# A change to a kernel

A Trainium2 kernel in raw Bass. Each change is traced through the code before it is run; then its result is given, and at the end why.

## The inputs

The reference program's inputs, by name, type and shape:

~~~text
x: float32 [32, 256, 128]
adj: float32 [32, 256, 256]
L0_gnn_w_se: float32 [3, 128]
L0_gnn_b_se: float32 [3]
L0_gnn_conv1_w: float32 [128, 128, 1]
L0_gnn_bn1_g: float32 [128]
L0_gnn_bn1_b: float32 [128]
L0_gnn_bn1_m: float32 [128]
L0_gnn_bn1_v: float32 [128]
L0_gnn_conv2_w: float32 [128, 128, 17]
L0_gnn_bn2_g: float32 [128]
L0_gnn_bn2_b: float32 [128]
L0_gnn_bn2_m: float32 [128]
L0_gnn_bn2_v: float32 [128]
L0_gnn_w_msg: float32 [128, 128]
L0_gnn_b_msg: float32 [128]
L0_gnn_w_ih: float32 [384, 256]
L0_gnn_b_ih: float32 [384]
L0_gnn_w_hh: float32 [384, 128]
L0_gnn_b_hh: float32 [384]
L1_gnn_eps: float32 [1]
L1_gnn_W1: float32 [128, 256]
L1_gnn_b1: float32 [256]
L1_gnn_W2: float32 [256, 128]
L1_gnn_b2: float32 [128]
~~~

## The kernel

This version passes the check below. Parts that the changes do not touch are left out, as marked.

~~~python
import concourse.bass as bass
from concourse import mybir
from contextlib import ExitStack
F32 = mybir.dt.float32
F32R = mybir.dt.float32r
ALU = mybir.AluOpType
ACT = mybir.ActivationFunctionType
BN_EPS = 1e-5
LN_EPS = 1e-5
def build_program(nc, x, adj, w_se, b_se, conv1_w, bn1_g, bn1_b, bn1_m, bn1_v, conv2_w, bn2_g, bn2_b, bn2_m,
                  bn2_v, w_msg, b_msg, w_ih, b_ih, w_hh, b_hh, eps, W1, b1, W2, b2, out):
    B, N, D = x.shape
    HID = W1.shape[1]
    TAPS = conv2_w.shape[2]
    P = 128
    BP = 2
    PAIRS = B // BP
    QUADS = PAIRS // 2
    M = N // 2
    T = BP * N
    TILES = T // P
    PAD = TAPS // 2
    J = N // 4
    JP = J + 5
    HP = 4 * JP
# ... lines 26 to 28 left out
    HALF = 4 * J
    AHEAD = 3
    RING, NAT_RING, T_RING = 4, 3, 5
    SQ = 32
# ... lines 33 to 52 left out
    GATE_R, GATE_Z, GATE_N = range(3)
# ... lines 54 to 57 left out
    BN1, BN2, BIH, BHH, B1 = 0, 4, 8, 11, 14
    VECS = 16
# ... lines 60 to 62 left out
    with ExitStack() as ctx:
        def sb(name, shape, dt=F32):
            return ctx.enter_context(nc.sbuf_tensor(name, shape, dt))
        def sem(name):
            return ctx.enter_context(nc.semaphore(name))
        ps = ctx.enter_context(nc.psum_tensor("ps", [P, 8, 512], F32))
        CV, A1, DA, DB, GR, GNH, GNI, GZ = range(8)
        ident = sb("ident", [P, P])
        conv1_nat = sb("conv1_nat", [P, D])
        late = sb("late", [P, D * TAPS])
# ... lines 73 to 79 left out
        cols = sb("cols", [P, VECS])
# ... lines 81 to 88 left out
        gin2 = sb("gin2", [P, 2, D])
# ... lines 90 to 96 left out
        b_rs = sb("b_rs", [P, 1])
        b_zs = sb("b_zs", [P, 1])
# ... lines 99 to 102 left out
        b2_row = sb("b2_row", [P, D])
        diag = sb("diag", [P, P])
        minus_half = sb("minus_half", [P, 2 * TILES])
        ln_eps = sb("ln_eps", [P, 2 * TILES])
# ... lines 107 to 109 left out
        xT = [sb(f"xT{k}", [P, T]) for k in range(T_RING)]
# ... lines 111 to 114 left out
        last_y2 = g1[:, 0:T].rearrange("c (t f) -> c t f", f=D)
# ... lines 116 to 132 left out
        hidden = sb("hidden", [P, 2, T])
# ... lines 134 to 141 left out
        r_t = sb("r_t", [P, T])
        z_t = sb("z_t", [P, T])
        ghn = sb("ghn", [P, T])
        u = sb("u", [P, T])
        n_t = sb("n_t", [P, T])
        d = sb("d", [P, T])
        yT = sb("yT", [P, T])
        st = sb("st", [P, 2 * TILES, 6])
        mean = sb("mean", [P, 2 * TILES])
        half = sb("half", [P, 2 * TILES])
        sq = sb("sq", [P, 2 * TILES])
        var = sb("var", [P, 2 * TILES])
# ... lines 154 to 159 stand in the diff
        h_hi = sb("h_hi", [P, T], F32R)
        h_lo = sb("h_lo", [P, T], F32R)
        h_plain = v_t[:].rearrange("c v j -> c (v j)")[:, 0:T]
        ident_zero = sem("ident_zero")
        ident_ready = sem("ident_ready")
# ... lines 165 to 200 left out
        out_free = [sem(f"out_free{k}") for k in range(2)]
# ... lines 202 to 210 left out
        r_done = sem("r_done")
        z_done = sem("z_done")
        n_done = sem("n_done")
        y_turned = sem("y_turned")
        agg_done = sem("agg_done")
        hidden0_done = sem("hidden0_done")
        hidden1_done = sem("hidden1_done")
        gin_done = sem("gin_done")
# ... lines 219 to 223 left out
        exp_ready = sem("exp_ready")
# ... lines 225 to 228 left out
        ghn_ready = sem("ghn_ready")
        r_tanh = sem("r_tanh")
        z_tanh = sem("z_tanh")
        n_ready = sem("n_ready")
        x1_ready = sem("x1_ready")
        h_hi_ready = sem("h_hi_ready")
        h_copied = sem("h_copied")
        hidden_ready = sem("hidden_ready")
        out_ready = sem("out_ready")
# ... lines 238 to 252 left out
        u_done = sem("u_done")
        w_ready = sem("w_ready")
        e_ready = sem("e_ready")
        y_ready = sem("y_ready")
        last_d_ready = sem("last_d_ready")
        ln_stats = sem("ln_stats")
        ln_sums = sem("ln_sums")
        ln_terms = sem("ln_terms")
# ... lines 261 to 266 stand in the diff
        lr_built = sem("lr_built")
        d_ready = sem("d_ready")
# ... lines 269 to 274 stand in the diff
        def tile_range(piece):
            return range(2 * piece[0], 2 * (piece[0] + piece[1]))
        def columns_of(piece):
            return slice(N * piece[0], N * (piece[0] + piece[1]))
        def y_bank(n, piece):
            if piece == WHOLE:
                return A1 if n == PAIRS - 1 else GR
            return (GR, CV)[piece[0]]
        def agg_bank(n, piece):
            if piece == WHOLE:
                return GNH if n == PAIRS - 1 else A1
            return (GNI, GZ)[piece[0]]
        def hidden_psum(piece, h):
            if piece == WHOLE:
                return ps[:, DA + h, :]
            return ps[:, ((GNH, GR), (DA, DB))[piece[0]][h], 0:N]
# ... lines 291 to 307 stand in the diff
        assert sum(n for _, _, n in WAVES) == BLOCKS
        def wave_of(block_):
            return 1 + max(n for n, (_, first, _) in enumerate(WAVES) if first <= block_)
        STEPS = 6
        POINT_BANK = {minus(0): CV, plus(0): GNI, minus(1): GNH, plus(1): CV, minus(2): GNI, plus(2): CV, INF: GNH}
        def conv1_bank(k):
            if k < AHEAD:
                return GNI if k == 0 else GR
            return CV if k % 2 == 0 else GNI
        def out_tile(i):
            return out_nat[i % 2]
        block = ctx.enter_context(nc.Block())
        @block.sync
        def _(sp):
            def load_x(k):
                if k >= NAT_RING:
                    sp.wait_ge(x_turned, k - NAT_RING + 1)
                for at in range(P // SQ):
                    dst = x_sq[k % NAT_RING][at * SQ:(at + 1) * SQ].rearrange("n (r c) -> n r c", c=SQ)
                    sp.dma_start(dst, x_squares[k, at]).then_inc(x_loaded[k % NAT_RING], 16)
            def load_adj(i):
                if i >= 2:
                    sp.wait_ge(adj_turned, i - 1)
                for k in range(P // SQ):
                    for b in range(BP):
                        dst = adj_sq[i % 2][k * SQ:(k + 1) * SQ, b].rearrange("n t (r c) -> n t r c", c=SQ)
                        sp.dma_start(dst, adj_squares[i, k, :, b]).then_inc(adj_loaded[i % 2], 16)
            def store(i):
                sp.wait_ge(out_ready, i + 1)
                sp.dma_start(out_pairs[i], out_tile(i)[:].rearrange("p (b t) d -> p b t d", b=BP))\
                    .then_inc(out_free[i % 2], 16)
            load_x(0)
            sp.dma_start(conv1_nat[:], conv1_w.rearrange("o i k -> o (i k)")).then_inc(conv1_loaded, 16)
            for k, vector in enumerate((bn1_v, bn1_g, bn1_b, bn1_m)):
                sp.dma_start(vecs[BN1 + k:BN1 + k + 1, :], vector.unsqueeze(0)).then_inc(vecs_loaded, 16)
            load_x(1)
            sp.dma_start(msg_nat[:], w_msg).then_inc(msg_loaded, 16)
            sp.dma_start(se_nat[:], w_se).then_inc(msg_loaded, 16)
            load_x(2)
            sp.dma_start(hh_nat[:], w_hh.rearrange("(g o) i -> o g i", g=3)).then_inc(hh_loaded, 16)
            load_adj(0)
            sp.dma_start(ih_nat[:], w_ih.rearrange("(g o) i -> o g i", g=3)).then_inc(ih_loaded, 16)
            sp.dma_start(gin1[:], W1).then_inc(gin_loaded, 16)
            sp.dma_start(gin2[:], W2.rearrange("(h p) d -> p h d", h=2)).then_inc(gin_loaded, 16)
# ... lines 352 to 354 left out
            for i in range(PAIRS):
                if i + AHEAD + NAT_RING < PAIRS:
                    load_x(i + AHEAD + NAT_RING)
                if i + 2 < PAIRS:
                    load_adj(i + 2)
# ... lines 360 to 367 stand in the diff
                sp.wait_ge(out_free[k], 16 * (QUADS + k))
        @block.gpsimd
        def _(pool):
            pool.memset(ident[:], 0.0).then_inc(ident_zero, 1)
# ... lines 372 to 377 left out
            pool.memset(ln_eps[:, LN1_SLOTS], 4 * LN_EPS)
# ... lines 379 to 382 left out
            pool.memset(minus_half[:], -0.5).then_inc(consts_ready, 1)
            for dst, vector in ((bse_row, b_se), (bmsg_row, b_msg), (b2_row, b2), (eps_col, eps)):
                pool.dma_start(dst[:], vector.partition_broadcast(P)).then_inc(rows_loaded, 16)
# ... lines 386 to 391 left out
            pool.tensor_tensor(bn_r[:], bn_t[:], minus_half[:, 0:2], ALU.pow).then_inc(bn_rsqrt, 1)
            pool.wait_ge(bn_ready, 1)
            pool.tensor_tensor(ls[:].rearrange("c p a -> c (p a)"), bn_scale[:, 1:2].to_broadcast([P, 6]),
                               lambdas[:].rearrange("c p a -> c (p a)"), ALU.mult).then_inc(ls_ready, 1)
            def build_lr(k):
                hi, lo = lr[:, :, 0:3], lr[:, :, 6:9]
                if k >= 1:
                    pool.wait_ge(lr_turned, k)
                pool.wait_ge(s_ready, k + 1)
                pool.tensor_tensor(s_sq[:], s_nat[:], s_nat[:], ALU.mult)
                pool.tensor_tensor(lr[:, :, 12:15], s_nat[:], s_nat[:], ALU.mult)
                pool.tensor_copy(hi, s_nat[:]).then_inc(s_hi_ready, 1)
                pool.wait_ge(s_hi_ready, k + 1)
                pool.tensor_tensor(lo, s_nat[:], hi.bitcast(F32), ALU.subtract)
                pool.tensor_tensor(lr[:, :, 15:18], s_sq[:], lr[:, :, 12:15].bitcast(F32),
                                   ALU.subtract).then_inc(s_lo_ready, 1)
                pool.tensor_copy(lr[:, :, 3:6], hi.bitcast(F32))
                for at in (0, 6):
                    pool.tensor_scalar(lr[:, :, S_PAD + at:S_PAD + at + 3], hi.bitcast(F32), -2.0, 0.0,
                                       ALU.mult, ALU.add)
                pool.wait_ge(s_lo_ready, k + 1)
                pool.tensor_tensor(lr[:, :, S_PAD + 18:S_PAD + 24], lr[:, :, 12:18].bitcast(F32),
                                   zeros[:], ALU.add)
                pool.tensor_copy(lr[:, :, 9:12], lo.bitcast(F32))
                for at in (3, 9):
                    ins = pool.tensor_scalar(lr[:, :, S_PAD + at:S_PAD + at + 3], lo.bitcast(F32), -2.0, 0.0,
                                             ALU.mult, ALU.add)
                ins.then_inc(lr_built, 1)
            def scale_shift(n, slots):
                pool.wait_ge(ln_terms, n)
                pool.tensor_tensor(neg_mean[:, slots], mean[:, slots], minus_half[:, slots], ALU.mult)
                pool.wait_ge(ln_var, n)
                pool.tensor_tensor(rstd[:, slots], var[:, slots], minus_half[:, slots], ALU.pow).then_inc(ln_rstd, 1)
# ... lines 425 to 435 stand in the diff
            pool.wait_ge(gin_loaded, 16 * 2)
# ... lines 437 to 460 stand in the diff
            for k, vector in enumerate((bn2_v, bn2_g, bn2_b, bn2_m)):
                act.dma_start(vecs[BN2 + k:BN2 + k + 1, :], vector.unsqueeze(0)).then_inc(vecs_loaded, 16)
            for at, vector in ((BIH, b_ih), (BHH, b_hh), (B1, b1)):
                n = vector.shape[0] // P
                act.dma_start(vecs[at:at + n, :], vector.rearrange("(k c) -> k c", k=n)).then_inc(vecs_loaded, 16)
            def copy_x(k):
                act.wait_ge(x_turned, k + 1)
                act.activation(x_hi[k % RING][:], xT[k % T_RING][:], ACT.Copy).then_inc(x_hi_ready, 1)
            def first_conv_out(k):
# ... lines 470 to 473 left out
                src = ps[:, conv1_bank(k), :].rearrange("c (b n) -> c b n", b=BP)
                dst = hs[:, at * HP:(at + BP) * HP].rearrange("c (b n) -> c b n", b=BP)[:, :, PAD:PAD + N]
                act.activation(dst, src, ACT.Relu, bias=bn_shift[:, 0:1], scale=bn_scale[:, 0:1])\
                    .then_inc(h1_ready, 1)
            def shift_x(k):
# ... lines 479 to 481 left out
                act.activation(yc[(k // 2) % 2][:, k % 2, :], xT[k % T_RING][:], ACT.Identity,
                               bias=bn_shift[:, 1:2]).then_inc(xs_ready, 1)
            def relu_msg(k):
# ... lines 485 to 487 left out
                act.activation(msg[k % 2][:], msg_pre[:], ACT.Relu).then_inc(msg_ready, 1)
# ... lines 489 to 514 left out
            def conv_first(i):
                act.wait_ge(conv_added, i // 2 + 1)
                if i >= 1:
                    act.wait_ge(z_done, i)
                act.activation(xc_hi[:], yc[(i // 2) % 2][:, i % 2, :], ACT.Relu).then_inc(xc_hi_ready, 1)
            def xn_first(i):
                act.wait_ge(xn_done, i + 1)
                act.activation(xn_hi[:], ps[:, GNI, :], ACT.Copy).then_inc(xn_hi_ready, 1)
            def gate_hidden(i):
                act.wait_ge(xgate_done, i + 1)
                act.activation(ghn[:], ps[:, GNH, :], ACT.Identity, bias=cols[:, BHH + GATE_N:BHH + GATE_N + 1])\
                    .then_inc(ghn_ready, 1)
            def reset_gate(i):
                act.wait_ge(r_done, i + 1)
                act.activation(r_t[:], ps[:, GR, :], ACT.Tanh, bias=b_rs[:], scale=0.5).then_inc(r_tanh, 1)
            def update_gate(i):
# ... lines 531 to 544 stand in the diff
            def agg_first(n):
                act.wait_ge(agg_done, n)
                act.activation(h_hi[:], ps[:, A1, :], ACT.Copy).then_inc(h_hi_ready, 1)
            def agg_copy(n, piece=WHOLE):
# ... lines 549 to 560 stand in the diff
                if i >= 2:
                    act.wait_ge(out_free[i % 2], 16 * (i // 2))
                for t in range(TILES):
                    ins = act.activation(out_tile(i)[:, t, :], y2[:, t, :], ACT.Identity,
                                         bias=shift[:, TILES + t:TILES + t + 1],
                                         scale=rstd[:, TILES + t:TILES + t + 1])
                ins.then_inc(out_ready, 1)
            def copy_wave(n):
                bank, first, blocks = WAVES[n]
# ... lines 570 to 573 left out
            act.activation(conv1_hi[:], ps[:, GZ, 0:P], ACT.Copy).then_inc(conv1_hi_ready, 1)
            copy_x(0)
            act.wait_ge(vecs_turned, 1)
            act.activation(cols[:], ps[:, CV, 0:VECS], ACT.Copy).then_inc(cols_ready, 1)
# ... lines 578 to 584 left out
            act.activation(msgse[:, 0:P + 3], ps[:, GZ, 0:P + 3], ACT.Copy).then_inc(msgse_ready, 1)
# ... lines 586 to 603 left out
            for i in range(PAIRS - 1):
                q, even = i // 2, i % 2 == 0
                ahead = q + 1 if not even and q + 1 < QUADS else None
# ... lines 607 to 657 left out
                reset_gate(i)
                if ahead is not None:
                    v_first(ahead, 2)
                update_gate(i)
                if message(i) is not None:
                    relu_msg(message(i))
            last = PAIRS - 1
            conv_first(last)
            exponential(last)
# ... lines 667 to 691 stand in the diff
                dve.wait_ge(x_loaded[k % NAT_RING], 16 * (P // SQ) * (k // NAT_RING + 1))
                dve.transpose(xT[k % T_RING][:], x_sq[k % NAT_RING][:]).then_inc(x_turned, 1)
            def split_x(k):
                dve.wait_ge(x_hi_ready, k + 1)
                dve.tensor_tensor(x_lo[k % RING][:], xT[k % T_RING][:], x_hi[k % RING][:].bitcast(F32),
                                  ALU.subtract).then_inc(x_ready, 1)
            def split_wave(n):
                bank, first, blocks = WAVES[n]
                dve.wait_ge(w_hi_ready, n + 1)
                dve.tensor_tensor(w_lo[:, first:first + blocks, :], ps[:, bank, 0:blocks * P],
                                  w_hi[:, first:first + blocks, :].bitcast(F32), ALU.subtract).then_inc(w_split, 1)
            def padded(tile, at, n=2):
                return tile[:, at:at + 4 * VN].rearrange("c (j s) -> c j s", s=4)[:, :, 0:n]
            def v_pair(q, a, step):
# ... lines 706 to 710 left out
                dve.scalar_tensor_tensor(v_t[:, minus(a), :], ev[:, :, 0], -ALPHAS[a], ev[:, :, 1],
                                         ALU.mult, ALU.add).then_inc(v_ready, 1)
            def v_unit_first(q):
# ... lines 714 to 717 left out
                dve.tensor_tensor(ev[:], ev[:], padded(hs, 0), ALU.add).then_inc(v_step, 1)
            def v_differences(q):
                dve.tensor_tensor(g1[:], hs[:, 2:2 + GLEN], hs[:, 0:GLEN], ALU.subtract).then_inc(v_step, 1)
# ... lines 721 to 788 left out
            def turn_adj(i):
                dve.wait_ge(adj_loaded[i % 2], 16 * (P // SQ) * BP * (i // 2 + 1))
                if i < 2:
                    dve.wait_ge(u_ready, 3)
                else:
                    dve.wait_ge(agg_done, i - 1)
                dve.transpose(adjT[i % 2][:].rearrange("c b n -> c (b n)"),
                              adj_sq[i % 2][:].rearrange("c b t n -> c (b t n)")).then_inc(adj_turned, 1)
            def mask(i):
                dve.wait_ge(adj_turned, i + 1)
                dve.wait_ge(exp_ready, i + 1)
                if i >= 1:
                    dve.wait_ge(xn_done, i)
                dve.tensor_tensor(amask[:], adjT[i % 2][:], expd[:], ALU.mult).then_inc(amask_ready, 1)
# ... lines 803 to 813 left out
            def new_gate(i):
                dve.wait_ge(r_tanh, i + 1)
                dve.wait_ge(ghn_ready, i + 1)
                dve.scalar_tensor_tensor(u[:], r_t[:], 1.0, ghn[:], ALU.add, ALU.mult).then_inc(u_done, 1)
                dve.wait_ge(n_done, i + 1)
                dve.wait_ge(u_done, i + 1)
                dve.scalar_tensor_tensor(u[:], u[:], 0.5, ps[:, GNI, :], ALU.mult, ALU.add).then_inc(w_ready, 1)
            def state_out(i):
                dve.wait_ge(z_tanh, i + 1)
                dve.wait_ge(d_ready, i + 1)
                dve.scalar_tensor_tensor(d[:], z_t[:], 1.0, d[:], ALU.add, ALU.mult).then_inc(e_ready, 1)
# ... lines 825 to 834 stand in the diff
                dve.wait_ge(y2_ready, n)
# ... lines 836 to 843 stand in the diff
                dve.tensor_tensor(var[:, slots], st[:, slots, 2], st[:, slots, 5], ALU.add).then_inc(ln_sums, 1)
# ... lines 845 to 851 stand in the diff
                    .then_inc(ln_var, 1)
            def agg_second(n):
                dve.wait_ge(h_hi_ready, n)
                dve.tensor_tensor(h_lo[:], ps[:, A1, :], h_hi[:].bitcast(F32), ALU.subtract).then_inc(h_ready, 1)
            def ln2_residual(n, piece=WHOLE):
                ts = tiles_of(piece)
                dve.wait_ge(gin_done, n)
                dve.wait_ge(x1b_ready, n)
                src = ps[:, out_bank(piece), :].rearrange("c (t f) -> c t f", t=TILES)[:, ts]
                dve.tensor_tensor((y2 if piece == WHOLE else last_y2)[:, ts], src, x1b[:, ts], ALU.add)\
                    .then_inc(y2_ready, 1)
# ... lines 863 to 871 left out
            dve.tensor_tensor(parts_unit[1], taps[:, :, :, 3], taps[:, :, :, 1], ALU.add).then_inc(tap_terms, 1)
# ... lines 873 to 876 left out
            dve.tensor_tensor(u_unit[0], parts_unit[0], parts_unit[1], ALU.subtract).then_inc(u_ready, 1)
# ... lines 878 to 924 left out
            for i in range(PAIRS - 1):
                q, even = i // 2, i % 2 == 0
                ahead = q + 1 if not even and q + 1 < QUADS else None
# ... lines 928 to 971 left out
                else:
# ... lines 973 to 977 left out
                    if ahead is not None:
                        conv_sum(ahead, 0)
                    conv_second(i)
                    if ahead is not None:
                        v_other(ahead, 2)
                new_gate(i)
                if message(i) is not None:
                    message_out(message(i))
                if ahead is not None:
                    v_second(ahead, 2)
                if i >= 1:
# ... lines 989 to 1035 stand in the diff
                pe.matmul(dst, w_hi[:, block_, :], moving_hi, start=start, stop=False)
                pe.matmul(dst, w_hi[:, block_, :], moving_lo, start=False, stop=False)
                return pe.matmul(dst, w_lo[:, block_, :], moving_hi, start=False, stop=stop)
            def gate_product(bank, source, g, moving_hi, moving_lo, start, stop):
                return split_product(ps[:, bank, :], GATE[source] + g, moving_hi[:], moving_lo[:], start, stop)
            def point(q, v):
# ... lines 1042 to 1044 left out
                dst = ps[:, POINT_BANK[v], 0:HALF].rearrange("c (b j) -> c b j", b=4)
# ... lines 1046 to 1049 left out
            def point_minus(q, a):
# ... lines 1051 to 1056 left out
                elif a == 1:
                    if i >= 0:
                        pe.wait_ge(ghn_ready, i + 1)
                    else:
                        pe.wait_ge(rows_ready, 1)
                elif a == 2 and i >= 1:
                    pe.wait_ge(w_ready, i)
                point(q, minus(a)).then_inc(minus_done, 1)
            def point_plus(q, a):
                i = 2 * q + (-1 if a == 0 else 0)
                if q == 0:
                    pe.wait_ge(w_split, wave_of(point_block(plus(a), 3)))
                if a == 0 and i < 0:
                    pe.wait_ge(h1_ready, 1)
                elif a == 0 and i >= 1:
                    pe.wait_ge(w_ready, i)
                elif a == 1:
                    pe.wait_ge(minus_copied, 3 * q + 1)
                    if q >= 1 and 2 * q + 2 < PAIRS:
                        pe.wait_ge(h1_ready, 2 * q + 3)
                elif a == 2:
                    pe.wait_ge(pm_ready, 3 * q + 2)
                point(q, plus(a)).then_inc(plus_done, 1)
# ... lines 1080 to 1085 left out
            def turn_wave(n):
                bank, first, blocks = WAVES[n]
# ... lines 1088 to 1119 left out
            def first_conv(k):
# ... lines 1121 to 1127 left out
                dst, hi, lo = ps[:, conv1_bank(k), :], x_hi[k % RING][:], x_lo[k % RING][:]
# ... lines 1129 to 1182 left out
            def x_reset_gate(i):
                if i >= 1:
                    pe.wait_ge(x1_ready, i)
                    pe.wait_ge(r_tanh, i)
# ... lines 1187 to 1191 left out
            def conv_gates(i):
                pe.wait_ge(xc_ready, i + 1)
                for g, bank, done in ((GATE_R, GR, r_done), (GATE_N, GNI, n_done), (GATE_Z, GZ, z_done)):
                    gate_product(bank, FROM_CONV, g, xc_hi, xc_lo, False, True).then_inc(done, 1)
# ... lines 1196 to 1201 left out
            def neighbours(i):
                pe.wait_ge(msg_ready, i + 1)
                pe.wait_ge(amask_ready, i + 1)
                if i % 2 == 0 and head(i) is not None:
# ... lines 1206 to 1208 left out
                batch_products(WHOLE, GNI, msg[i % 2], amask).then_inc(xn_done, 1)
            def turn_y(n, piece=WHOLE):
                bank = y_bank(n, piece)
                pe.wait_ge(y_ready, n)
                for t in tile_range(piece):
# ... lines 1214 to 1220 stand in the diff
            def gin_hidden(n, i):
                pe.wait_ge(gin_split, 1)
                pe.wait_ge(h_ready, n)
                pe.wait_ge(exp_ready, i + 1)
                for h, done in ((0, hidden0_done), (1, hidden1_done)):
                    dst, out_cols = hidden_psum(WHOLE, h), slice(h * P, (h + 1) * P)
                    pe.matmul(dst, gin1_hi[:, out_cols], h_hi[:], start=True, stop=False)
                    pe.matmul(dst, gin1_hi[:, out_cols], h_lo[:], start=False, stop=False)
                    pe.matmul(dst, gin1_lo[:, out_cols], h_hi[:], start=False, stop=True).then_inc(done, 1)
            def plain_hidden(n, h, piece=WHOLE):
# ... lines 1231 to 1246 stand in the diff
            pe.wait_ge(conv1_loaded, 16)
            pe.transpose(ps[:, GZ, 0:P], conv1_nat[:], ident[:]).then_inc(conv1_turned, 1)
            pe.wait_ge(vecs_loaded, 16 * 11)
            pe.transpose(ps[:, CV, 0:VECS], vecs[:], ident[0:VECS, 0:VECS]).then_inc(vecs_turned, 1)
# ... lines 1251 to 1258 left out
            pe.transpose(ps[:, GZ, P:P + 3], se_nat[:], ident[0:3, 0:3]).then_inc(msgse_turned, 1)
# ... lines 1260 to 1276 left out
            for i in range(PAIRS - 1):
                q, even = i // 2, i % 2 == 0
                ahead = q + 1 if not even and q + 1 < QUADS else None
                if i >= 1:
                    turn_lr(i)
                if even:
# ... lines 1283 to 1288 stand in the diff
                    pe.wait_ge(h1_ready, 3)
                    turn_wave(6)
                distances(i)
                if i == 0:
                    pe.wait_ge(hh_loaded, 16)
                    pe.wait_ge(w_split, 6)
# ... lines 1295 to 1301 stand in the diff
                    first_conv(head(i))
                if i == 0:
                    turn_wave(8)
                    pe.wait_ge(ih_loaded, 16)
                    pe.wait_ge(w_split, wave_of(DOUBLE))
                    turn_wave(9)
                if even:
                    point_plus(q, 2)
# ... lines 1310 to 1312 left out
                if i == 0:
                    pe.wait_ge(exp_ready, 1)
# ... lines 1315 to 1334 left out
            last = PAIRS - 1
            hi, lo = x_hi[last % RING], x_lo[last % RING]
            distances(last)
            x_gates(last)
            pe.wait_ge(r_tanh, last)
            gate_product(GR, FROM_X, GATE_R, hi, lo, True, False)
            pe.wait_ge(y2_ready, last - 1)
            turn_y(last)
            pe.wait_ge(xc_ready, PAIRS)
            pe.wait_ge(w_ready, last)
            for g, bank in ((GATE_R, GR), (GATE_N, GNI), (GATE_Z, GZ)):
                gate_product(bank, FROM_CONV, g, xc_hi, xc_lo, g == GATE_N, False)
            pe.wait_ge(msg_ready, PAIRS)
# ... lines 1348 to 1365 stand in the diff
                for h in range(2):
                    plain_hidden(PAIRS + k, h, HALVES[k])
            for k in range(BP):
                gin_out(PAIRS + k, HALVES[k])
# ... lines 1370 to 1389 left out
~~~

## The check

Each version is built for the chip and then run in the instruction-level simulator with its race detector on. The run must end, and the outputs must be finite and agree with the reference within bounds. A version can fail by a data race, a semaphore race, a deadlock, NaN or inf, wrong values, a read of memory that it has not written, or a refusal by the build. The simulator fills memory that was never written with NaN and refuses most reads of bytes that still belong to an earlier tile. The race detector takes semaphore waits and drains, with what follows from them, as order. Queue order serves between TensorE's matmuls and transposes, except in the row-tile case below; on another engine it does not order a compute instruction's write after an earlier compute instruction's read, whatever the distance. It also counts as data races, when nothing orders them, two engines on one PSUM bank and 32-partition quadrant, reads included; two matmuls from different row tiles of one tiling mode into one bank and quadrant; and two Pool instructions in which different Q7 cores both read or both write the same 16 partitions, the cores being counted from each operand's start partition. A wait on an engine's compute instruction covers its earlier compute instructions. Most reads of SBUF or PSUM bytes last written under another tensor's name are refused, padding included.

## Change 1, to the kernel above

~~~diff
--- before.py
+++ after.py
@@ -154,6 +154,7 @@
         rstd = sb("rstd", [P, 2 * TILES])
         shift = sb("shift", [P, 2 * TILES])
         neg_mean = sb("neg_mean", [P, 2 * TILES])
+        moments = sb("moments", [P, TILES, 2])
         x1 = sb("x1", [P, TILES, D])
         mix_x1 = x1[:].rearrange("c t f -> c (t f)")
         mix = (yT[:, 0:2 * P], u[:, 0:2 * P], mix_x1[:, 0:2 * P], mix_x1[:, 2 * P:4 * P])
@@ -261,6 +262,11 @@
         ln_var = sem("ln_var")
         h_ready = sem("h_ready")
         y2_ready = sem("y2_ready")
+        tail_stats = sem("tail_stats")
+        tail_moments = sem("tail_moments")
+        tail_var = sem("tail_var")
+        tail_x1_ready = sem("tail_x1_ready")
+        tail_hidden_ready = sem("tail_hidden_ready")
         last_out_ready = sem("last_out_ready")
         s_hi_ready = sem("s_hi_ready")
         s_lo_ready = sem("s_lo_ready")
@@ -269,6 +275,7 @@
         ln_rstd = sem("ln_rstd")
         ln_shift = sem("ln_shift")
         x1b_ready = sem("x1b_ready")
+        tail_rstd = sem("tail_rstd")
         WHOLE, HALVES = (0, BP), ((0, 1), (1, 1))
         def tiles_of(piece):
             return slice(2 * piece[0], 2 * (piece[0] + piece[1]))
@@ -291,17 +298,16 @@
         def out_bank(piece):
             return A1 if piece == WHOLE else (GNI, GZ)[piece[0]]
         LN1_SLOTS, LN2_SLOTS, BOTH_SLOTS = slice(0, TILES), slice(TILES, 2 * TILES), slice(0, 2 * TILES)
-        def half_slots(piece):
-            return slice(2 * piece[0], 2 * (piece[0] + piece[1]))
         def head(i):
             return i + AHEAD if i + AHEAD < PAIRS else None
         def message(i):
             return i + 2 if i + 2 < PAIRS else None
         def ln_slots(i):
             return BOTH_SLOTS if i >= 2 else LN1_SLOTS
-        TAIL_LN1 = [PAIRS + k for k in range(BP)]
-        TAIL_LN2_WHOLE = PAIRS + BP
-        TAIL_LN2 = [PAIRS + BP + 1 + k for k in range(BP)]
+        TAIL_LN1_WHOLE = 1
+        TAIL_LN1 = [2 + k for k in range(BP)]
+        TAIL_LN2 = [2 + BP + k for k in range(BP)]
+        TAIL_JOINT_LN2 = PAIRS
         WAVES = [(DA, UNIT, 4), (CV, W16, 1), (DB, UNIT + 4, 4), (A1, DOUBLE, 4), (GZ, DOUBLE + 4, 4),
                  (GZ, HALVED, 4), (GR, HALVED + 4, 4), (GZ, GATE[FROM_X], 3), (GR, INF_TAPS, 4),
                  (A1, GATE[FROM_NMP], 3), (DA, GATE[FROM_CONV], 3)]
@@ -360,8 +366,8 @@
                 if i >= 2:
                     store(i - 2)
             store(PAIRS - 2)
-            for k, ready in enumerate((out_ready, last_out_ready)):
-                sp.wait_ge(ready, (PAIRS, 1)[k])
+            for k in range(BP):
+                sp.wait_ge(last_out_ready, k + 1)
                 sp.dma_start(out_pairs[PAIRS - 1][:, k], out_tile(PAIRS - 1)[:, 2 * k:2 * k + 2, :])\
                     .then_inc(out_free[(PAIRS - 1) % 2], 16)
             for k in range(2):
@@ -425,11 +431,9 @@
                 pool.wait_ge(ln_rstd, n)
                 pool.tensor_tensor(shift[:, slots], neg_mean[:, slots], rstd[:, slots], ALU.mult)\
                     .then_inc(ln_shift, 1)
-            def add_b2(n, piece=WHOLE):
-                ts = tiles_of(piece)
+            def add_b2(n):
                 pool.wait_ge(x1_ready, n)
-                pool.tensor_tensor(x1b[:, ts], x1[:, ts],
-                                   b2_row[:].unsqueeze(1).to_broadcast([P, 2 * piece[1], D]), ALU.add)\
+                pool.tensor_tensor(x1b, x1[:], b2_row[:].unsqueeze(1).to_broadcast([P, TILES, D]), ALU.add)\
                     .then_inc(x1b_ready, 1)
             pool.wait_ge(rows_loaded, 16 * 4)
             build_lr(0)
@@ -437,24 +441,36 @@
             pool.tensor_copy(gin1_hi[:], gin1[:]).then_inc(gin_hi_ready, 1)
             pool.wait_ge(gin_hi_ready, 1)
             pool.tensor_tensor(gin1_lo[:], gin1[:], gin1_hi[:].bitcast(F32), ALU.subtract).then_inc(gin_split, 1)
-            for i in range(PAIRS):
+            for i in range(PAIRS - 1):
                 if i >= 1:
                     scale_shift(i, ln_slots(i))
-                if i + 1 < PAIRS:
-                    build_lr(i + 1)
+                build_lr(i + 1)
                 if i >= 1:
                     add_b2(i)
-                if i + 1 < PAIRS:
-                    pool.wait_ge(n_ready, i + 1)
-                    pool.tensor_tensor(d[:], xT[i % T_RING][:], n_t[:], ALU.subtract).then_inc(d_ready, 1)
-            for k in range(BP):
-                scale_shift(TAIL_LN1[k], tiles_of(HALVES[k]))
+                pool.wait_ge(n_ready, i + 1)
+                pool.tensor_tensor(d[:], xT[i % T_RING][:], n_t[:], ALU.subtract).then_inc(d_ready, 1)
+            def tail_scale(n, piece):
+                ts = tiles_of(piece)
+                pool.wait_ge(tail_var, n)
+                pool.tensor_tensor(rstd[:, ts], moments[:, ts, 1], minus_half[:, ts], ALU.pow).then_inc(tail_rstd, 1)
+            def tail_b2(n, piece):
+                ts = tiles_of(piece)
+                pool.wait_ge(tail_x1_ready, n)
+                pool.tensor_tensor(x1b[:, ts], x1[:, ts],
+                                   b2_row[:].unsqueeze(1).to_broadcast([P, 2 * piece[1], D]), ALU.add)\
+                    .then_inc(x1b_ready, 1)
+            tail_scale(TAIL_LN1_WHOLE, WHOLE)
+            pool.wait_ge(y2_ready, PAIRS - 2)
+            tail_b2(TAIL_LN1_WHOLE, WHOLE)
+            scale_shift(PAIRS - 1, LN2_SLOTS)
+            for k in range(BP):
+                tail_scale(TAIL_LN1[k], HALVES[k])
             pool.wait_ge(y2_ready, PAIRS - 1)
             for k in range(BP):
-                add_b2(PAIRS + k, HALVES[k])
-            scale_shift(TAIL_LN2_WHOLE, LN2_SLOTS)
-            for k in range(BP):
-                scale_shift(TAIL_LN2[k], half_slots(HALVES[k]))
+                tail_b2(TAIL_LN1[k], HALVES[k])
+            scale_shift(TAIL_JOINT_LN2, LN2_SLOTS)
+            for k in range(BP):
+                tail_scale(TAIL_LN2[k], HALVES[k])
         @block.scalar
         def _(act):
             act.dma_start(conv2_nat, conv2_w).then_inc(conv2_loaded, 16)
@@ -531,14 +547,24 @@
                 act.wait_ge(z_done, i + 1)
                 act.activation(z_t[:], ps[:, GZ, :], ACT.Tanh, bias=b_zs[:], scale=-0.5).then_inc(z_tanh, 1)
                 act.wait_ge(w_ready, i + 1)
-                for piece in (WHOLE,) if i + 1 < PAIRS else HALVES:
-                    cs = columns_of(piece)
-                    act.activation(n_t[:, cs], u[:, cs], ACT.Tanh, bias=cols[:, BIH + GATE_N:BIH + GATE_N + 1])\
-                        .then_inc(n_ready, 1)
-            def ln1_apply(n, ln, piece=WHOLE):
-                bank = y_bank(n, piece)
+                act.activation(n_t[:], u[:], ACT.Tanh, bias=cols[:, BIH + GATE_N:BIH + GATE_N + 1]).then_inc(n_ready, 1)
+            def last_reset(k):
+                cs = columns_of(HALVES[k])
+                act.wait_ge(r_done, PAIRS)
+                act.activation(r_t[:, cs], ps[:, GR, cs], ACT.Tanh, bias=b_rs[:], scale=0.5).then_inc(r_tanh, 1)
+            def last_update(k):
+                cs = columns_of(HALVES[k])
+                act.wait_ge(z_done, PAIRS)
+                act.activation(z_t[:, cs], ps[:, GZ, cs], ACT.Tanh, bias=b_zs[:], scale=-0.5).then_inc(z_tanh, 1)
+            def last_new(k):
+                cs = columns_of(HALVES[k])
+                act.wait_ge(w_ready, PAIRS + k)
+                act.activation(n_t[:, cs], u[:, cs], ACT.Tanh, bias=cols[:, BIH + GATE_N:BIH + GATE_N + 1])\
+                    .then_inc(n_ready, 1)
+            def ln1_apply(n, ln):
+                bank = y_bank(n, WHOLE)
                 act.wait_ge(ln_shift, ln)
-                for t in tile_range(piece):
+                for t in range(TILES):
                     ins = act.activation(x1[:, t, :], ps[:, bank, t * P:(t + 1) * P], ACT.Identity,
                                          bias=shift[:, t:t + 1], scale=rstd[:, t:t + 1])
                 ins.then_inc(x1_ready, 1)
@@ -549,12 +575,11 @@
                 cs = columns_of(piece)
                 act.wait_ge(agg_done, n)
                 act.activation(h_plain[:, cs], ps[:, agg_bank(n, piece), cs], ACT.Copy).then_inc(h_copied, 1)
-            def gin_relu(n, piece=WHOLE):
-                cs = columns_of(piece)
+            def gin_relu(n):
                 act.wait_ge(hidden0_done, n)
-                act.activation(hidden[:, 0, cs], hidden_psum(piece, 0), ACT.Relu, bias=cols[:, B1:B1 + 1])
+                act.activation(hidden[:, 0, :], hidden_psum(WHOLE, 0), ACT.Relu, bias=cols[:, B1:B1 + 1])
                 act.wait_ge(hidden1_done, n)
-                act.activation(hidden[:, 1, cs], hidden_psum(piece, 1), ACT.Relu, bias=cols[:, B1 + 1:B1 + 2])\
+                act.activation(hidden[:, 1, :], hidden_psum(WHOLE, 1), ACT.Relu, bias=cols[:, B1 + 1:B1 + 2])\
                     .then_inc(hidden_ready, 1)
             def ln2_apply(i, ln):
                 act.wait_ge(ln_shift, ln)
@@ -667,25 +692,22 @@
             gate_hidden(last)
             act.wait_ge(xn_done, PAIRS)
             act.activation(xn_hi[:], ps[:, CV, :], ACT.Copy).then_inc(xn_hi_ready, 1)
-            ln1_apply(last, last)
-            reset_gate(last)
-            update_gate(last)
             agg_copy(last)
+            for k in range(BP):
+                last_reset(k)
+            for k in range(BP):
+                last_new(k)
+                last_update(k)
+            gin_relu(last)
             ln2_apply(last - 2, last)
-            gin_relu(last)
-            for k in range(BP):
-                ln1_apply(PAIRS + k, TAIL_LN1[k], HALVES[k])
             for k in range(BP):
                 agg_copy(PAIRS + k, HALVES[k])
             for k in range(BP):
-                gin_relu(PAIRS + k, HALVES[k])
-            ln2_apply(PAIRS - 2, TAIL_LN2_WHOLE)
-            act.wait_ge(ln_shift, TAIL_LN2[0])
-            act.wait_ge(out_free[(PAIRS - 1) % 2], 16 * ((PAIRS - 1) // 2))
-            for t in tile_range(HALVES[0]):
-                ins = act.activation(out_tile(PAIRS - 1)[:, t, :], last_y2[:, t, :], ACT.Identity,
-                                     bias=shift[:, t:t + 1], scale=rstd[:, t:t + 1])
-            ins.then_inc(out_ready, 1)
+                cs = columns_of(HALVES[k])
+                act.wait_ge(hidden0_done, PAIRS + k)
+                act.activation(hidden[:, 0, cs], hidden_psum(HALVES[k], 0), ACT.Relu, bias=cols[:, B1:B1 + 1])\
+                    .then_inc(hidden_ready, 1)
+            ln2_apply(PAIRS - 2, TAIL_JOINT_LN2)
         @block.vector
         def _(dve):
             def turn_x(k):
@@ -825,10 +847,10 @@
                 dve.wait_ge(e_ready, i + 1)
                 dve.scalar_tensor_tensor(yT[:], xT[i % T_RING][:], 4.0, d[:], ALU.mult, ALU.subtract)\
                     .then_inc(y_ready, 1)
-            def ln1_tiles(n, piece=WHOLE):
-                bank = y_bank(n, piece)
+            def ln1_tiles(n):
+                bank = y_bank(n, WHOLE)
                 dve.wait_ge(y_turned, n)
-                for t in tile_range(piece):
+                for t in range(TILES):
                     ins = dve.bn_stats(st[:, t, :], ps[:, bank, t * P:(t + 1) * P])
                 return ins
             def ln2_tiles(n):
@@ -836,8 +858,7 @@
                 for t in range(TILES):
                     ins = dve.bn_stats(st[:, TILES + t, :], y2[:, t, :])
                 return ins
-            def join_halves(n, slots, ins, eps_slots=None):
-                eps_slots = eps_slots or slots
+            def join_halves(n, slots, ins):
                 ins.then_inc(ln_stats, 1)
                 dve.wait_ge(ln_stats, n)
                 dve.tensor_tensor(half[:, slots], st[:, slots, 1], st[:, slots, 4], ALU.subtract)
@@ -845,7 +866,7 @@
                 dve.tensor_tensor(mean[:, slots], st[:, slots, 1], st[:, slots, 4], ALU.add)
                 dve.wait_ge(ln_sums, n)
                 dve.tensor_tensor(sq[:, slots], half[:, slots], half[:, slots], ALU.mult)
-                dve.scalar_tensor_tensor(var[:, slots], var[:, slots], 1.0 / D, ln_eps[:, eps_slots],
+                dve.scalar_tensor_tensor(var[:, slots], var[:, slots], 1.0 / D, ln_eps[:, slots],
                                          ALU.mult, ALU.add).then_inc(ln_terms, 1)
                 dve.wait_ge(ln_terms, n)
                 dve.scalar_tensor_tensor(var[:, slots], sq[:, slots], 0.25, var[:, slots], ALU.mult, ALU.add)\
@@ -989,47 +1010,82 @@
                     ln2_residual(i)
             last = PAIRS - 1
             conv_second(last)
+            turn_adj(last)
             state_out(last - 1)
-            ln2_tiles(last - 1)
-            ins = ln1_tiles(last)
-            turn_adj(last)
+            def tail_variance(n, piece, tile, eps):
+                ts = tiles_of(piece)
+                for t in tile_range(piece):
+                    ins = dve.bn_stats(st[:, t, :], tile(t))
+                ins.then_inc(tail_stats, 1)
+                dve.wait_ge(tail_stats, n)
+                for t in tile_range(piece):
+                    ins = dve.bn_aggr(moments[:, t, :], st[:, t, :])
+                ins.then_inc(tail_moments, 1)
+                dve.wait_ge(tail_moments, n)
+                dve.tensor_scalar(moments[:, ts, 1], moments[:, ts, 1], eps, None, ALU.add).then_inc(tail_var, 1)
+            def tail_apply(n, piece, dst, src):
+                dve.wait_ge(tail_rstd, n)
+                for t in tile_range(piece):
+                    ins = dve.tensor_scalar(dst[:, t, :], src(t), moments[:, t, 0:1], rstd[:, t:t + 1],
+                                            ALU.subtract, ALU.mult)
+                return ins
+            def y_tiles(n, piece):
+                return lambda t: ps[:, y_bank(n, piece), t * P:(t + 1) * P]
+            dve.wait_ge(y_turned, last)
+            tail_variance(TAIL_LN1_WHOLE, WHOLE, y_tiles(last, WHOLE), 4 * LN_EPS)
             mask(last)
-            join_halves(last, BOTH_SLOTS, ins)
             adj_diagonal(last)
+            dve.wait_ge(agg_done, last - 1)
+            dve.wait_ge(x1b_ready, last - 1)
+            tail_apply(TAIL_LN1_WHOLE, WHOLE, x1, y_tiles(last, WHOLE)).then_inc(tail_x1_ready, 1)
             dve.wait_ge(xn_hi_ready, PAIRS)
             dve.tensor_tensor(xn_lo[:], ps[:, CV, :], xn_hi[:].bitcast(F32), ALU.subtract).then_inc(xn_ready, 1)
-            new_gate(last)
-            for k in range(BP):
-                cs = columns_of(HALVES[k])
-                dve.wait_ge(n_ready, PAIRS + k)
-                dve.wait_ge(z_tanh, PAIRS)
-                last_x = xT[(PAIRS - 1) % T_RING]
+            ins = ln2_tiles(last - 1)
+            join_halves(last, LN2_SLOTS, ins)
+            last_x = xT[last % T_RING]
+            for k in range(BP):
+                n, cs = PAIRS + k, columns_of(HALVES[k])
+                dve.wait_ge(r_tanh, n)
+                dve.wait_ge(ghn_ready, PAIRS)
+                dve.scalar_tensor_tensor(u[:, cs], r_t[:, cs], 1.0, ghn[:, cs], ALU.add, ALU.mult).then_inc(u_done, 1)
+                dve.wait_ge(n_done, PAIRS)
+                dve.wait_ge(u_done, n)
+                dve.scalar_tensor_tensor(u[:, cs], u[:, cs], 0.5, ps[:, GNI, cs], ALU.mult, ALU.add)\
+                    .then_inc(w_ready, 1)
+            for k in range(BP):
+                n, cs = PAIRS + k, columns_of(HALVES[k])
+                dve.wait_ge(n_ready, n)
                 dve.tensor_tensor(d[:, cs], last_x[:, cs], n_t[:, cs], ALU.subtract).then_inc(last_d_ready, 1)
                 dve.wait_ge(last_d_ready, 1 + k)
-                dve.scalar_tensor_tensor(d[:, cs], z_t[:, cs], 1.0, d[:, cs], ALU.add, ALU.mult)\
-                    .then_inc(e_ready, 1)
-                dve.wait_ge(e_ready, PAIRS + k)
+                dve.wait_ge(z_tanh, n)
+                dve.scalar_tensor_tensor(d[:, cs], z_t[:, cs], 1.0, d[:, cs], ALU.add, ALU.mult).then_inc(e_ready, 1)
+                dve.wait_ge(e_ready, n)
                 dve.scalar_tensor_tensor(yT[:, cs], last_x[:, cs], 4.0, d[:, cs], ALU.mult, ALU.subtract)\
                     .then_inc(y_ready, 1)
             for k in range(BP):
-                ins = ln1_tiles(PAIRS + k, HALVES[k])
-                join_halves(TAIL_LN1[k], tiles_of(HALVES[k]), ins)
+                dve.wait_ge(y_turned, PAIRS + k)
+                tail_variance(TAIL_LN1[k], HALVES[k], y_tiles(PAIRS + k, HALVES[k]), 4 * LN_EPS)
+            dve.wait_ge(agg_done, last)
+            dve.wait_ge(x1b_ready, last)
+            for k in range(BP):
+                tail_apply(TAIL_LN1[k], HALVES[k], x1, y_tiles(PAIRS + k, HALVES[k])).then_inc(tail_x1_ready, 1)
+            dve.wait_ge(out_ready, last - 1)
             ln2_residual(last)
             ins = ln2_tiles(last)
-            join_halves(TAIL_LN2_WHOLE, LN2_SLOTS, ins)
+            join_halves(TAIL_JOINT_LN2, LN2_SLOTS, ins)
+            for k in range(BP):
+                cs = columns_of(HALVES[k])
+                dve.wait_ge(hidden1_done, PAIRS + k)
+                dve.tensor_scalar(hidden[:, 1, cs], hidden_psum(HALVES[k], 1), cols[:, B1 + 1:B1 + 2], 0.0,
+                                  ALU.add, ALU.max).then_inc(tail_hidden_ready, 1)
             for k in range(BP):
                 ln2_residual(PAIRS + k, HALVES[k])
                 dve.wait_ge(y2_ready, PAIRS + k)
-                for t in tile_range(HALVES[k]):
-                    ins = dve.bn_stats(st[:, t, :], last_y2[:, t, :])
-                join_halves(TAIL_LN2[k], half_slots(HALVES[k]), ins,
-                            slice(TILES, TILES + 2))
-            dve.wait_ge(ln_shift, TAIL_LN2[1])
+                tail_variance(TAIL_LN2[k], HALVES[k], lambda t: last_y2[:, t, :], LN_EPS)
             dve.wait_ge(out_free[(PAIRS - 1) % 2], 16 * ((PAIRS - 1) // 2))
-            for t in tile_range(HALVES[1]):
-                ins = dve.tensor_scalar(out_tile(PAIRS - 1)[:, t, :], last_y2[:, t, :], rstd[:, t:t + 1],
-                                        shift[:, t:t + 1], ALU.mult, ALU.add)
-            ins.then_inc(last_out_ready, 1)
+            for k in range(BP):
+                tail_apply(TAIL_LN2[k], HALVES[k], out_tile(PAIRS - 1), lambda t: last_y2[:, t, :])\
+                    .then_inc(last_out_ready, 1)
         @block.tensor
         def _(pe):
             def split_product(dst, block_, moving_hi, moving_lo, start, stop):
@@ -1214,7 +1270,10 @@
                     ins = pe.transpose(ps[:, bank, t * P:(t + 1) * P], yT[:, t * P:(t + 1) * P], ident[:])
                 ins.then_inc(y_turned, 1)
             def aggregate(n, i, piece=WHOLE):
-                pe.wait_ge(x1_ready, n)
+                if n < PAIRS - 1:
+                    pe.wait_ge(x1_ready, n)
+                else:
+                    pe.wait_ge(tail_x1_ready, n - PAIRS + 2)
                 pe.wait_ge(adj_diag_ready, i + 1)
                 bank = agg_bank(n, piece)
                 batch_products(piece, bank, x1, adjT[i % 2]).then_inc(agg_done, 1)
@@ -1231,16 +1290,19 @@
                 pe.wait_ge(h_copied, n - PAIRS + 2)
                 pe.matmul(hidden_psum(piece, h), gin1[:, h * P:(h + 1) * P], h_plain[:, columns_of(piece)],
                           start=True, stop=True).then_inc((hidden0_done, hidden1_done)[h], 1)
+            def out_tiles(bank, tiles):
+                for t in tiles:
+                    for h in range(2):
+                        ins = pe.matmul(ps[:, bank, t * P:(t + 1) * P], hidden[:, h, t * P:(t + 1) * P],
+                                        gin2[:, h, :], start=(h == 0), stop=(h == 1))
+                return ins
             def gin_out(n, piece=WHOLE):
-                bank = out_bank(piece)
                 pe.wait_ge(hidden_ready, n)
                 if n < PAIRS - 1:
                     pe.wait_ge(h_ready, n)
-                for t in tile_range(piece):
-                    for h in range(2):
-                        ins = pe.matmul(ps[:, bank, t * P:(t + 1) * P], hidden[:, h, t * P:(t + 1) * P],
-                                        gin2[:, h, :], start=(h == 0), stop=(h == 1))
-                ins.then_inc(gin_done, 1)
+                if piece != WHOLE:
+                    pe.wait_ge(tail_hidden_ready, n - PAIRS + 1)
+                out_tiles(out_bank(piece), tile_range(piece)).then_inc(gin_done, 1)
             pe.wait_ge(ident_ready, 1)
             for _ in range(28):
                 pe.transpose(ps[:, GNI, 0:P], ident[:], ident[:])
@@ -1283,6 +1345,8 @@
                     point_plus(q, 1)
                 elif ahead is not None:
                     point_minus(ahead, 0)
+                if i == 1:
+                    point_plus(ahead, 0)
                 if i >= 1:
                     turn_y(i)
                 if i == 0:
@@ -1295,7 +1359,7 @@
                     turn_wave(7)
                 if even:
                     point_minus(q, 2)
-                elif ahead is not None:
+                elif ahead is not None and i > 1:
                     point_plus(ahead, 0)
                 x_gates(i)
                 if head(i) is not None:
@@ -1348,18 +1412,19 @@
             pe.wait_ge(amask_ready, PAIRS)
             pe.wait_ge(pm_ready, 3 * QUADS)
             batch_products(WHOLE, CV, msg[last % 2], amask).then_inc(xn_done, 1)
+            pe.wait_ge(ghn_ready, PAIRS)
+            aggregate(last, last - 1)
             pe.wait_ge(xn_ready, PAIRS)
             for g, bank, done in ((GATE_R, GR, r_done), (GATE_N, GNI, n_done), (GATE_Z, GZ, z_done)):
                 gate_product(bank, FROM_NMP, g, xn_hi, xn_lo, False, True).then_inc(done, 1)
-            pe.wait_ge(ghn_ready, PAIRS)
-            aggregate(last, last - 1)
+            pe.wait_ge(exp_ready, PAIRS)
+            for h in range(2):
+                plain_hidden(last, h)
             turn_y(PAIRS, HALVES[0])
-            pe.wait_ge(exp_ready, PAIRS)
-            plain_hidden(last, 0)
+            pe.wait_ge(hidden_ready, last)
+            out_tiles(out_bank(WHOLE), tile_range(HALVES[0]))
             turn_y(PAIRS + 1, HALVES[1])
-            plain_hidden(last, 1)
-            pe.wait_ge(x1_ready, last)
-            gin_out(last)
+            out_tiles(out_bank(WHOLE), tile_range(HALVES[1])).then_inc(gin_done, 1)
             for k in range(BP):
                 aggregate(PAIRS + k, last, HALVES[k])
             for k in range(BP):
~~~

### Trace

1. Hunks in order.
 - `moments` [P, TILES, 2] is added (32 bytes per partition), with semaphores `tail_stats`, `tail_moments`, `tail_var`, `tail_x1_ready`, `tail_hidden_ready`, `tail_rstd`.
 - The tail constants are renumbered: LN1 whole 1, halves 2 and 3, LN2 halves 4 and 5, joint LN2 = PAIRS.
 - SP stores the last pair on `last_out_ready` 1 and 2.
 - Pool: `add_b2` loses its piece, the loop stops at PAIRS-1, and `tail_scale`/`tail_b2` appear.
 - ACT: the last gates go by halves; LN1 apply and one ReLU row leave ACT.
 - DVE: bn_aggr-based `tail_variance`, `tail_apply`, half-wise gates and a `hidden[:,1]` ReLU.
 - PE: `aggregate` waits on `tail_x1_ready`, `out_tiles` appears, `point_plus(ahead, 0)` moves earlier for i = 1, and the tail is reordered.

2. Counts of `tail_var`, `tail_stats`, `tail_moments`, `tail_rstd`. DVE calls `tail_variance` with n = 1, 2, 3, 4, 5; each increments all three once. Pool's `tail_scale` runs with 1, 2, 3, 4, 5, once each. These agree. `ln_stats`, `ln_sums`, `ln_terms`, `ln_var`: the loop reaches PAIRS-2, then `join_halves(last, LN2_SLOTS)` = PAIRS-1 and TAIL_JOINT_LN2 = PAIRS. Pool's `scale_shift(PAIRS-1)` and `scale_shift(PAIRS)` match.

3. Counts of `x1_ready` and `tail_x1_ready`. `ln1_apply` in the loop gives x1_ready up to PAIRS-2 = last-1. `aggregate(last, ...)` has n = PAIRS-1, so it waits tail_x1_ready >= 1; n = PAIRS waits 2, PAIRS+1 waits 3. DVE increments once for WHOLE, then once per half. `x1b_ready`: loop PAIRS-2, then last, PAIRS, PAIRS+1; `ln2_residual(PAIRS+k)` waits those. Does some printed wait still use x1_ready = last? `x_reset_gate(i)` waits x1_ready i with i at most last-1, which is met.

4. ACT halves. `r_tanh` ends at PAIRS+1; DVE waits PAIRS and PAIRS+1. `z_tanh` likewise, with DVE waiting n. `n_ready` PAIRS+k. `w_ready` PAIRS+k is waited by `last_new(k)`. DVE issues both u halves before any n_ready wait, so `last_new(1)` does not depend on a later step. `last_reset(0)` reads GR after r_done PAIRS, and PE's later GR writer is `turn_y(PAIRS, HALVES[0])`, into `y_bank` GR. It waits y_ready PAIRS, which follows n_ready PAIRS. `last_new(0)` follows both `last_reset` calls on ACT, so a wait on it covers them. GR is free. `turn_y(PAIRS+1)` writes CV; CV's readers xn_hi (ACT) and xn_lo (DVE) finish before xn_ready.

5. Overwriting r_t, z_t, n_t: `last_reset(0)` writes r_t columns last read by `new_gate(last-1)`. ACT waits r_done PAIRS; PE's gates follow `pe.wait_ge(w_ready, last)`, which covers that `new_gate`. z_t was last read by `state_out(last-1)`; `turn_y(last)` waits y_ready last, and z_done follows. n_t is read by Pool's d at last-1: d_ready precedes that state_out. Closed.

6. DVE writes `u[:, cs]` while ACT's n_t for last-1 read u: n_ready last precedes d_ready, which DVE waited. `d[:, cs]` written by DVE was read by yT earlier: `y_ready` to PE and `y_turned` back to DVE via `wait_ge(y_turned, last)`. yT written: read by `turn_y(last)`, covered by the same wait.

7. x1 overwrite by `tail_apply(TAIL_LN1_WHOLE)`. Earlier readers are `aggregate(last-1)`, covered by `agg_done, last-1`, and Pool's `add_b2(last-1)`, covered by `x1b_ready, last-1`. ACT's writes came before those. For halves: `agg_done, last` and `x1b_ready, last`. mean lies in `moments[:, t, 0:1]`; is it overwritten too early? `tail_variance(2)` writes moments after `tail_apply(1)` in DVE order; does a wait order this write after the earlier reads? DVE waited n_ready, y_turned PAIRS and tail_stats in between; `tail_stats` 2 is a DVE instruction's completion, covering earlier ones. For k = 1, slots are disjoint. `st` slots 0-3: bn_stats writes at n = 2 follow reads by bn_aggr covered by tail_moments 1. At LN2, st writes follow tail_moments 3.

8. First writes to st at TAIL_LN1_WHOLE: the previous reads of `st[:, LN1]` were `join_halves(last-1, BOTH)`, waited through ln_terms. The LN2 slots of st are rewritten by `ln2_tiles(last-1)`; same closure. `rstd[:, 0:4]` is rewritten by Pool's `tail_scale(1)` while ACT's `ln1_apply(last-1)` had read it. Pool waits tail_var 1. DVE before that waited y_turned last; PE's `turn_y(last)` has y_ready last, behind `z_tanh, last`. Where ACT issues ln1_apply(last-1) against that update_gate lies in omitted lines; Pool itself ran `add_b2(last-1)`, waiting x1_ready last-1, before tail_scale. Closed directly.

9. rstd later: `tail_scale(2)` writes rstd 0:2 after `tail_apply(1)` read it; tail_var 2 covers. `tail_scale(4)`: tail_apply of 2 and 3 precede tail_var 4. `scale_shift(PAIRS-1, LN2_SLOTS)` overwrites rstd/shift LN2 slots read by ACT's `ln2_apply` of the previous pass (last-3, using ln_shift last-1). Pool waits ln_terms last and ln_var last. DVE reaches these after `xn_hi_ready, PAIRS`; ACT issues that xn_hi in the tail after the loop, so ln2_apply(last-3) is earlier on ACT. For PAIRS: DVE waits `out_ready, last-1` = PAIRS-2, which is ln2_apply(last-2)'s increment, since pair index i gives i+1. That orders shift, rstd and y2 reads before `ln2_residual(last)`.

10. x1b overwrite by `tail_b2(1)`: read by `ln2_residual(last-1)`; Pool waits y2_ready PAIRS-2 = last-1. Halves wait y2_ready PAIRS-1 = last. Could this cycle? `ln2_residual(last)` on DVE follows `tail_apply` of both halves, which needs x1b_ready last from tail_b2(1) and tail_rstd 2, 3. Pool runs tail_b2(1), scale_shift(PAIRS-1), tail_scale(2), (3), then waits y2_ready PAIRS-1. DVE's out_ready last-1 needs ACT `ln2_apply(last-2)`, behind `gin_relu(last)`, which needs hidden0/1_done last from PE `plain_hidden(last)`, which needs h_copied 1. No edge returns.

11. PE tail order: aggregate(last) into GNH waits ghn_ready PAIRS; needs adj_diag_ready last. `plain_hidden(last)` writes DA, DB after exp_ready PAIRS. `turn_y(PAIRS)` needs DVE's y, then `hidden_ready, last` and out tiles into A1. A1's readers: `tail_apply(1)` read y_bank(last) = A1; tail_x1_ready 1 was waited by aggregate(last) on PE. out_tiles(HALVES[1]) into A1, columns 256-511; gin_done last, no reader meanwhile. A start matmul clears bits for the bank, yet each tile's group closes before the next.

12. Half aggregates go to GNI, GZ. GNI readers: DVE's u halves; PE waited y_ready. GZ: z_tanh halves; y_ready PAIRS+1 covers. h_plain overwritten at columns: plain_hidden(last) reads, hidden0/1_done waited by gin_relu(last) on ACT. plain_hidden halves: GNH, GR for k = 0. GNH read by agg_copy(last); GR read by DVE `tail_apply(2)`, both covered through tail_x1_ready. DA/DB for k = 1: read by gin_relu, hidden_ready waited.

13. hidden overwritten by ACT row 0 and DVE row 1, against `out_tiles` reads: DVE waited gin_done last; ACT waits hidden0_done PAIRS+k, later PE work. hidden_ready counts PAIRS+k; tail_hidden_ready waits 1 and 2. gin_out halves write GNI, GZ, read by agg_copy halves before h_copied. Does DVE's `cols` scalar exist by then? cols is written by ACT early; DVE's many waits on later ACT work cover it.

14. last_y2 lies in g1, and out_tile(last) waits out_free. `bn_aggr` gives mean and variance: with 6 stats of D = 128, even/odd halves, the variance matches the old sum/D + 0.25·diff². eps 4·LN_EPS matches LN1's `ln_eps`, with y doubled. Subtract then multiply by rstd needs no shift. Pow on Pool is already used elsewhere.

15. SP: last store waits last_out_ready 1, 2; out_ready now ends at PAIRS-1, and `store(PAIRS-2)` waits that. Is out_tile(last) ordered? DVE waits out_free at 16·((PAIRS-1)//2). Final wait 16·(QUADS+k) still counts two stores for the last slot.

16. `point_plus(ahead, 0)` moves for i = 1: bank CV, waits plus w_ready 1. Could CV still hold unread data? point_minus(1, 0) also writes CV just before, and reading of that is signalled by `minus_copied`. For q = 1, a = 0: POINT_BANK[plus(0)] is GNI, not CV. GNI's reader for i = 0 is new_gate(0), w_ready 1, which is waited. Next: is GNI rewritten before being read? For i = 1, x_gates follows both placements, and `turn_y(1)` writes GR. head(1) = 4 puts conv1_bank(4) in CV after both placements. First-loop work between them, `distances(1)`, uses banks in left-out lines; DVE's and ACT's demand order for plus(0) is likewise partly hidden. The data it reads, `v_hi` and `v_lo` for ahead, has its wait in `point_minus` lines left out.

17. Could that move deadlock? It needs v of quad 1 plus(0) before `turn_y(1)` rather than after `distances(1)`. point_minus(1, 0), immediately before, needs the same even/odd intermediate from DVE. DVE's ln1 for i = 1 waits y_turned; whether the second v point is issued ahead is in left-out lines 928 to 971, and no cycle is shown.

18. Weighing: the riskiest new access is the tail overwrite of x1, closed by `dve.wait_ge(agg_done, last)` and `dve.wait_ge(x1b_ready, last)`. The residual doubt is the i = 1 move. The forecast is a pass.

Verdict before the run: it passes the check (chance of passing: 73 in 100).

### Result

The version passed the check. It also gave the right result on a Trainium2 chip.

## Why change 1 passed

A near version failed with a data race:

~~~text
RaceCondition: Single-core race (core 0)
WRITE(late) without proper synchronization with prior op READ(late) which is Activation instruction #443, but this WRITE is only synchronized with Activation instructions through #442.
Prior Instruction I-1708 : ACT Activation wait:S[out_free1]>=96 out=[dt.float32@late_set+1536:[[2176, 128], [1, 128]]] in=[dt.float32@late_set+512:[[2176, 128], [1, 128]], dt.float32@shift_set+4:[[8, 128], [1, 1]], dt.float32@rstd_set+4:[[8, 128], [1, 1]], 0] func=ActivationFunctionType.Identity 
[cut]
~~~

From that version to this one:

~~~diff
--- before.py
+++ after.py
@@ -1070,4 +1070,5 @@
             for k in range(BP):
                 tail_apply(TAIL_LN1[k], HALVES[k], x1, y_tiles(PAIRS + k, HALVES[k])).then_inc(tail_x1_ready, 1)
+            dve.wait_ge(out_ready, last - 1)
             ln2_residual(last)
             ins = ln2_tiles(last)
~~~

The easiest place to break is the `y2` buffer. ACT now runs `gin_relu(last)` before `ln2_apply(last - 2, last)`; in the passing kernel the order was the reverse. There, `ln2_residual(last)` on DVE waited `gin_done`, which PE gives only after `hidden_ready, last`. That wait covered `gin_relu(last)` and all earlier ACT work, so also the reads of `y2`. After the swap it stops one step short. The added `dve.wait_ge(out_ready, last - 1)` covers the last tile of `ln2_apply(last - 2)`, since pair index last-2 gives increment last-1.

The near version lacks only that line. Its reader, ACT #443, is an Identity with `shift_set+4` and `rstd_set+4`, which is tile 0 of an LN2 apply. Its wait `out_free1>=96` means pair 13, which is last-2 if PAIRS is 16. "Only synchronized through #442" fits the second ReLU of `gin_relu(last)`, the ACT instruction just before. The writer is cut from the message; it is likely `ln2_residual(last)`. The deciding rule comes from the message and the check: a wait on an engine's compute instruction covers its earlier compute instructions, not later ones.

The trace in hindsight. The forecast was right. Step 9 decided it, tying `out_ready, last-1` to `ln2_apply(last-2)` and ordering its `y2` reads before `ln2_residual(last)`. Step 16 first says "bank CV" for the moved `point_plus(ahead, 0)`; `POINT_BANK[plus(0)]` is GNI, as the same step then corrects. Recounting the other steps gave no other false number. Step 18 names the `x1` overwrite as the riskiest access; the near run points to `y2`, which step 9 had closed. Steps 16 and 17 rested partly on left-out lines, and step 17's shared intermediate for the two points was a guess. The pass in the simulator, and the right result on the chip, settle their doubts about bank use and deadlock for this version.

To carry over. When two blocks swap places on one engine, check each wait elsewhere that covered the block now issued later: a wait reaching only the block now first no longer protects the buffer which the other still reads.
